# A change to a kernel

A Trainium2 kernel in raw Bass. Each change is traced through the code before it is run; then its result is given, and at the end why.

## The inputs

From the reference program:

~~~python
kernel_name = 'mk_xattn_ffn_d2_seqx_r4_91e8bc'
~~~

The reference program's inputs, by name, type and shape:

~~~text
x: float32 [4, 512, 512]
ctx_1024: float32 [4, 512, 256]
L0_xattn_in_proj_w: float32 [512, 256]
L0_xattn_conv_w: float32 [512, 1, 4]
L0_xattn_conv_b: float32 [512]
L0_xattn_x_proj_w: float32 [48, 512]
L0_xattn_dt_proj_w: float32 [512, 16]
L0_xattn_dt_proj_b: float32 [512]
L0_xattn_A_log: float32 [512, 16]
L0_xattn_D: float32 [512]
L0_ffn_Wr: float32 [512, 32]
L0_ffn_Wg: float32 [32, 512, 352]
L0_ffn_Wu: float32 [32, 512, 352]
L0_ffn_Wd: float32 [32, 352, 512]
L0_ffn_Wsg: float32 [512, 1408]
L0_ffn_Wsu: float32 [512, 1408]
L0_ffn_Wsd: float32 [1408, 512]
L0_ffn_Wse: float32 [512, 1]
L1_xattn_Wq: float32 [512, 512]
L1_xattn_bq: float32 [512]
L1_xattn_Wk: float32 [256, 512]
L1_xattn_bk: float32 [512]
L1_xattn_Wv: float32 [256, 512]
L1_xattn_bv: float32 [512]
L1_xattn_Wkv_dca: float32 [256, 1024]
L1_xattn_bkv_dca: float32 [1024]
L1_xattn_qn_w: float32 [32]
L1_xattn_qn_b: float32 [32]
L1_xattn_kn_w: float32 [32]
L1_xattn_kn_b: float32 [32]
L1_xattn_kn_dca_w: float32 [32]
L1_xattn_kn_dca_b: float32 [32]
L1_xattn_Wo: float32 [512, 512]
L1_xattn_bo: float32 [512]
L1_ffn_router_w: float32 [512, 32]
L1_ffn_router_bias: float32 [32]
L1_ffn_w_gate: float32 [32, 512, 256]
L1_ffn_w_up: float32 [32, 512, 256]
L1_ffn_w_down: float32 [32, 256, 512]
L1_ffn_sw_gate: float32 [512, 512]
L1_ffn_sw_up: float32 [512, 512]
L1_ffn_sw_down: float32 [512, 512]
~~~

## The kernel

This version passes the check below. Parts that the changes do not touch are left out, as marked.

~~~python
from contextlib import ExitStack
import numpy as np
import concourse.bass as bass
from concourse import mybir
F32 = mybir.dt.float32
BF16 = mybir.dt.bfloat16
I32 = mybir.dt.int32
ALU = mybir.AluOpType
ACT = mybir.ActivationFunctionType
AX_X = mybir.AxisListType.X
P = 128
B, S, H = 4, 512, 512
T = B * S
NT = T // P
# ... lines 15 to 21 left out
E = 32
# ... lines 23 to 27 left out
HALF = P // 2
NHALF1 = (T * K1 + E * (HALF - 1)) // HALF
NTILE1 = (NHALF1 + 1) // 2
NSLOT1 = NTILE1 * P
# ... lines 32 to 40 left out
NG = NH // HG
GW = HG * HD
ND = HG * DCA
# ... lines 44 to 50 left out
def hold(eng, sem, value, held):
    eng.wait_ge(sem, value)
    eng.sem_inc(held, 1)
class Pools:
    def __init__(self, nc, ctx):
        self.nc, self.ctx, self.sems, self.from0 = nc, ctx, [], []
    def sb(self, name, shape, dt=F32):
        return self.ctx.enter_context(self.nc.sbuf_tensor(name, shape, dt))
    def ps(self, name, shape):
        return self.ctx.enter_context(self.nc.psum_tensor(name, shape, F32))
# ... lines 61 to 66 left out
    def start_at_one(self):
        for i, s in enumerate(s for s in self.sems if s not in self.from0):
            (self.nc.gpsimd, self.nc.vector, self.nc.scalar, self.nc.sync)[i % 4].sem_inc(s, 1)
# ... lines 70 to 73 left out
def constants(nc, pl, c):
# ... lines 75 to 83 left out
    c["held"] = pl.sem("held")
    with ExitStack() as ctx, nc.Block() as block:
        own = lambda name, shape, dt=F32: ctx.enter_context(nc.sbuf_tensor(name, shape, dt))
        tri_all = own("tri_all", [P, P])
        idx_i = own("idx_i", [P, E], I32)
        tile_i = own("tile_i", [P, 3], I32)
        @block.gpsimd
        def _(pool):
# ... lines 92 to 96 left out
            pool.iota(idx_i[:, :], [[CAP, E]], base=1, channel_multiplier=0).then_inc(filled, 1)
            pool.iota(tile_i[:, :], [[1, 3]], base=0, channel_multiplier=3).then_inc(filled, 1)
            pool.wait_ge(filled, 7)
            pool.affine_select(out=c["ident"][:, :], in_=c["ident"][:, :], compare_op=ALU.not_equal, fill=1.0,
                               base=0, pattern=[[-1, P]], channel_multiplier=1).then_inc(made, 1)
            pool.affine_select(out=tri_all[:, :], in_=tri_all[:, :], compare_op=ALU.is_gt, fill=0.0,
                               base=0, pattern=[[1, P]], channel_multiplier=-1).then_inc(made, 1)
# ... lines 104 to 112 left out
def mamba_stage(nc, pl0, c, I, D, x):
    with ExitStack() as ctx:
        pl = Pools(nc, ctx)
        ctx.callback(pl.clear)
        RING = 4
        HB = TB // 2
# ... lines 119 to 153 left out
        sem = {n: pl.sem0("m_" + n) for n in (
            "win", "weights", "xin", "ctxin", "pad", "aexp", "aneg", "diag", "inproj", "xpadc", "conv", "u", "xproj",
            "xdc", "bcout", "bcin0", "bcin1", "bcin2", "bcin3", "dtmm", "abs", "relu", "exp", "onep", "corr", "ln",
            "soft", "dtsum", "dt", "du", "dA", "dBu", "scan", "hc", "dterm", "sum", "stats", "ve", "rs", "nb", "gate", "yz",
            "tr", "xadd", "zfill", "tap", "tapped")}
# ... lines 159 to 161 left out
        half = lambda h: slice(h * HB, (h + 1) * HB)
        FILLS = (T + P) // P + 1 + n_zero
        def convolved(b, t):
            return t + 1 if b == 0 else TB * b - HB + t + 1
        with nc.Block() as block:
# ... lines 167 to 206 left out
            def _(pool):
                def fill(i):
                    wide = bc(c["zeros"][:, :], 1, H // P)
                    if i <= (T + P) // P:
                        r = T + i * P
                        pool.dma_start(D["x0"][r:r + P, :].rearrange("p (c z) -> p c z", z=P), wide).then_inc(sem["zfill"], 16)
                    else:
                        r = (i - (T + P) // P - 1) * P
# ... lines 215 to 218 left out
                for it in range(N_IT):
# ... lines 220 to 223 left out
                    for h in range(2):
# ... lines 225 to 229 left out
                        pool.tensor_tensor(hc[:, it % 2, half(h), :], hs[:, it % 2, half(h), :],
# ... lines 231 to 233 left out
            def _(act):
# ... lines 235 to 292 left out
                def added(b, ts):
# ... lines 294 to 311 left out
                for it in range(N_IT):
                    b, n = it // NST, it % NST
                    if b > 0:
                        if n == 3:
                            added(b - 1, (0, 1))
                        if n == 4:
                            added(b - 1, (2, 3))
# ... lines 319 to 351 left out
            def _(dve):
# ... lines 353 to 416 left out
                def added(b, ts):
# ... lines 418 to 421 left out
                def core(it, halves=range(2)):
                    b, n, q = it // NST, it % NST, it % RING
                    dve.wait_ge(bcin[q], 32 * (it // RING + 1))
                    for h in halves:
                        if it > 0 or h > 0:
                            dve.wait_ge(sem["scan"], 2 * it + h)
                        dve.tensor_tensor(ps_b[:, :, :], du[:, b % 2, half(h), :], bc(bcst[:, q, 0, :], 1, HB), ALU.mult)\
# ... lines 429 to 433 left out
                        dve.tensor_tensor_scan(hs[:, it % 2, half(h), :].rearrange(flat),
                                               dA[:, it % 2, half(h), :].rearrange(flat),
# ... lines 436 to 461 left out
                added(B - 1, range(TB))
            @block.tensor
            def _(pe):
# ... lines 465 to 508 left out
                def turned(b, ls):
                    for lt in ls:
# ... lines 511 to 513 left out
                        elif b < B - 1:
# ... lines 515 to 583 left out
def select(dve, pause, step, ts, vals, m8, k, W, seg, gt, eq, cnt, cum):
# ... lines 585 to 593 left out
    step(dve.tensor_tensor(eq, vals, kth, ALU.is_equal))
    step(dve.tensor_reduce(cnt, gt, AX_X, ALU.add), wait=False)
# ... lines 596 to 600 left out
def route_stage(nc, c, I, D, x, L, route, ahead=None, out=None):
# ... lines 602 to 604 left out
    R = f"r{L}_"
# ... lines 606 to 609 left out
    with ExitStack() as ctx:
        pl = Pools(nc, ctx)
        ctx.callback(pl.clear)
        sb = lambda n, shape, dt=F32: pl.sb(R + n, shape, dt)
# ... lines 614 to 634 left out
        else:
# ... lines 636 to 639 left out
            base = sb("base", [P, E])
# ... lines 641 to 651 left out
        token_i = sb("token_i", [P, NT], I32)
# ... lines 653 to 655 left out
        if L == 1:
# ... lines 657 to 666 left out
            ti = sb("ti", [P, E], I32)
# ... lines 668 to 670 left out
            tei = sb("tei", [P, 3], I32)
# ... lines 672 to 678 left out
        sem = {n: pl.sem(R + n) for n in (
            "win", "winfirst", "wdin", "wrin", "stats", "ve", "rs", "xn", "tr", "xnT", "logits", "lgT", "back", "lg", "centred", "score", "gate",
            "chain", "sel", "pos", "idx", "idx0", "g", "u", "sg", "h", "down", "xadd", "eid", "eidout", "iota", "ones", "seg", "xout", "ahead")}
# ... lines 682 to 689 left out
        with nc.Block() as block:
            @block.sync
            def _(sp):
# ... lines 693 to 698 left out
                if L == 0:
# ... lines 700 to 703 left out
                    for b in range(B):
# ... lines 705 to 726 left out
                        if b == 2:
                            sp.wait_ge(sem["u"], 1 + B * FC)
                            load(A["row0"], D["xs0"][0:P, :])
# ... lines 730 to 736 left out
                else:
                    for a in range(2):
                        sp.dma_start(out[T + a * P:T + (a + 1) * P, :].rearrange("p (a z) -> p a z", z=P),
# ... lines 740 to 752 left out
            def _(pool):
# ... lines 754 to 762 left out
                pool.iota(token_i[:, :], [[P, NT]], base=1, channel_multiplier=1).then_inc(sem["iota"], 1)
# ... lines 764 to 766 left out
                for t in range(NT):
# ... lines 768 to 771 left out
                    for k in range(K):
# ... lines 773 to 777 left out
                        pool.indirect_dma_start(slots[:, :], bass.IndirectOffsetOnAxis(scat[:, t, k:k + 1], 0),
                                                xn[:, t, 0:XU], None, bounds_check=nslot - 1, oob_is_err=False)\
# ... lines 780 to 829 left out
            def _(dve):
# ... lines 831 to 837 left out
                def pause():
                    dve.sem_inc(c["held"], 1)
# ... lines 840 to 870 left out
                def slots_of(b, base1, between=None):
# ... lines 872 to 887 left out
                    for j in range(TB):
                        step(dve.tensor_tensor(hit[:, j, :, :], bc(slot[:, j, :], 1, K), bc(k8[:, j, 0:K], 2, E),
                                               ALU.is_equal), wait=j == TB - 1)
# ... lines 891 to 900 left out
                def first_slots(base1):
                    for t in range(TB):
# ... lines 903 to 907 left out
                        step(dve.tensor_tensor(one, bc(slot, 1, K), bc(kt[:, 0:K], 2, E), ALU.is_equal), wait=False)
# ... lines 909 to 936 left out
                dve.wait_ge(sem["iota"], 1 + 1)
# ... lines 938 to 945 left out
                else:
                    four = sb_[:, :, :].rearrange("p t (g i) -> p (t g) i", i=GR // 2)
                    for half in (range(0, NT // 2), range(NT // 2, NT)):
                        dve.wait_ge(sem["lg"], 1 + (half[-1] + 1) // TB)
                        at = slice(half[0], half[-1] + 1)
                        gat = slice(half[0] * GR, (half[-1] + 1) * GR)
# ... lines 952 to 963 left out
                        select(dve, pause, step, half, gs, m8, GSEL, GR, seg8, gm, geq, cnt, gcum)
                        step(dve.tensor_tensor(four[:, gat, :], four[:, gat, :],
                                               bc(gm[:, at, :].rearrange("p t g -> p (t g)"), 2, GR // 2), ALU.mult))
                        select(dve, pause, step, half, sb_, m8, K, E, seg, sel, eq, cnt, cum)
# ... lines 968 to 988 left out
                else:
                    step(dve.memset(ones_e[:, :], 1.0), wait=False)
                    step(dve.tensor_scalar(tf[:, :], ps_r[:, 0:E], 1.0, float(HALF - 1), ALU.max, ALU.add))
# ... lines 992 to 996 left out
                    step(dve.tensor_tensor(base[:, :], tcum[:, :], tf[:, :], ALU.subtract))
                    step(dve.tensor_scalar(base[:, :], base[:, :], float(HALF), 1.0, ALU.mult, ALU.add))
                    base1 = base
# ... lines 1000 to 1046 left out
            def _(pe):
                if L == 0:
                    pe.wait_ge(sem["wrin"], 1 + 16)
                def turn(b):
# ... lines 1051 to 1103 left out
                for b in range(B):
                    turn(b)
# ... lines 1106 to 1126 left out
def attention_tiles(pl, xnT, x):
# ... lines 1128 to 1136 left out
    a["row0"] = flat(3)[:, 0:XW]
# ... lines 1138 to 1163 left out
def expert_stage0(nc, c, I, D, x, A, first, xs):
    FR = F0 - 2 * P
    TILES = E // 2
    RING = 3
    XR = ROWS0
    HR = 3
    f3 = "p a b -> p (a b)"
    assert 2 * CAP == P
# ... lines 1172 to 1176 left out
    with ExitStack() as ctx:
        pl = Pools(nc, ctx)
        ctx.callback(pl.clear)
        W = first + [tile_views(pl.sb("e0_w2", [P, NT * XW]))]
        row = lambda t: A["row0"] if t == 0 else xs[:, t % XR, :]
# ... lines 1182 to 1186 left out
        yo = pl.sb("e0_yo", [P, RING, H])
        slot_i = pl.sb("e0_sloti", [P, TILES], I32)
        slot1 = pl.sb("e0_slot1", [P, TILES])
        spare_i = pl.sb("e0_sparei", [P, 1], I32)
        spare1 = pl.sb("e0_spare1", [P, 1])
# ... lines 1192 to 1196 left out
        dest = pl.sb("e0_dest", [P, RING, 1], I32)
# ... lines 1198 to 1212 left out
        sem = {n: pl.sem0("e0_" + n) for n in (
            "in0", "in1", "in2", "row0", "row1", "row2", "row3", "hin", "maskin", "tr", "xsT", "g", "u", "sg", "h", "htr", "hT",
            "down", "yo", "out", "preset", "iota", "named", "chosen", "rowed", "dest", "const", "ctxd", "meaned", "centred",
# ... lines 1216 to 1229 left out
        with nc.Block() as block:
            @block.sync
            def _(sp):
                def rows(t):
                    sp.dma_start(xs[:, t % XR, :], D["xs0"][t * P:(t + 1) * P, :]).then_inc(row_in[t % XR], 16)
                def fetch(t):
                    q = t % RING
                    if t >= RING:
                        sp.wait_ge(sem["down"], t - RING + 1)
                        sp.wait_ge(sem["dest"], t - RING + 1)
# ... lines 1240 to 1250 left out
            def _(pool):
                pool.iota(slot_i[:, :], [[P, TILES]], base=1, channel_multiplier=1).then_inc(sem["iota"], 1)
                pool.iota(spare_i[:, :], [[1, 1]], base=T + 1, channel_multiplier=1).then_inc(sem["iota"], 1)
                pool.memset(which[:, :], float(T + P)).then_inc(sem["const"], 1)
# ... lines 1255 to 1259 left out
                pool.affine_select(out=which[:, :], in_=which[:, :], compare_op=ALU.is_ge, fill=0.0, base=-CAP,
                                   pattern=[[0, 1]], channel_multiplier=1).then_inc(sem["iota"], 1)
                for m, top, width, span in ((mask_r, ND, HD, DCA), (mask_c, P, DCA, HD), (mask_b, P, HD, HD)):
                    pool.affine_select(out=m[0:top, :, :], in_=m[0:top, :, :], compare_op=ALU.is_ge, fill=0.0, base=0,
                                       pattern=[[-span, HG], [0, width]], channel_multiplier=1).then_inc(sem["const"], 1)
                for i, (m, top, width, span) in enumerate(((mask_r, ND, HD, DCA), (mask_c, P, DCA, HD), (mask_b, P, HD, HD))):
                    pool.wait_ge(sem["const"], 6 + i)
                    pool.affine_select(out=m[0:top, :, :], in_=m[0:top, :, :], compare_op=ALU.is_ge, fill=0.0, base=span - 1,
                                       pattern=[[span, HG], [0, width]], channel_multiplier=-1).then_inc(sem["const"], 1)
                def add(t):
                    pool.wait_ge(sem["yo"], t + 1)
                    if t > 0:
                        pool.wait_ge(sem["out"], 16 * t)
                    pool.indirect_dma_start(D["x0"][:, :], bass.IndirectOffsetOnAxis(dest[:, t % RING, 0:1], 0), yo[:, t % RING, :],
                                            None, bounds_check=2 * (T + P) - 1, oob_is_err=True, compute_op=ALU.add)\
# ... lines 1275 to 1296 left out
            def _(act):
# ... lines 1298 to 1302 left out
                def empty(t):
# ... lines 1304 to 1307 left out
                    act.wait_ge(sem["dest"], t + 1)
                    act.activation(yo[:, t % RING, :], ps_o[:, t % 2, :], ACT.Copy, scale=wrow[:, t % RING, :]).then_inc(sem["yo"], 1)
# ... lines 1310 to 1341 left out
            def _(dve):
# ... lines 1343 to 1355 left out
                def addressed(t):
# ... lines 1357 to 1360 left out
                    if t >= RING:
                        dve.wait_ge(sem["yo"], t - RING + 1)
                        dve.wait_ge(sem["out"], 16 * (t - RING + 1))
                    dve.scalar_tensor_tensor(out=mine[:, t % 2, :], in0=r[:, H + K0:H + 2 * K0], scalar=slot1[:, t:t + 1],
                                             in1=r[:, H:H + K0], op0=ALU.is_equal, op1=ALU.mult).then_inc(sem["named"], 1)
                    dve.scalar_tensor_tensor(out=pad[:, t % 2, :], in0=r[:, H + 2 * K0:H + 2 * K0 + 1], scalar=0.0,
                                             in1=spare1[:, :], op0=ALU.is_equal, op1=ALU.mult).then_inc(sem["named"], 1)
# ... lines 1368 to 1372 left out
                    dve.tensor_tensor(dest[:, q, :], row_f[:, t % 2, :], which[:, :], ALU.add).then_inc(sem["dest"], 1)
# ... lines 1374 to 1389 left out
                def head_in(name):
                    n = head_no[name]
                    landed(dve, name)
                    if n >= HR:
                        before = heads[n - HR]
                        landed(dve, (turn_of[before[0]], before[1]))
# ... lines 1396 to 1399 left out
                    dve.sem_inc(sem["cent"], 1)
# ... lines 1401 to 1431 left out
                dve.wait_ge(sem["iota"], 3)
                dve.tensor_copy(slot1[:, :], slot_i[:, :]).then_inc(sem["preset"], 1)
                dve.tensor_copy(spare1[:, :], spare_i[:, :]).then_inc(sem["preset"], 1)
# ... lines 1435 to 1469 left out
            def _(pe):
                half = lambda z: slice(z * CAP, (z + 1) * CAP)
# ... lines 1472 to 1480 left out
                def up(t):
# ... lines 1482 to 1485 left out
                    for ps, w, name in ((ps_g, "wg", "g"), (ps_u, "wu", "u")):
                        if t > 0:
                            pe.wait_ge(sem["sg"] if name == "g" else sem["h"], t)
                        for k in range(KH):
                            for z in range(2):
                                i = pe.matmul(ps[half(z), 0:F0], xsT[:, t % 2, k, half(z)], W[t % RING][w][:, z, k, :],
# ... lines 1492 to 1501 left out
                def down(t):
                    pe.wait_ge(sem["hT"], t + 1)
                    if t >= 2:
                        pe.wait_ge(sem["yo"], t - 1)
                    for f, m in chunks:
                        for z in range(2):
                            i = pe.matmul(ps_o[half(z), t % 2, :], hT[0:m, t % 2, f, half(z)], W[t % RING]["wd"][0:m, z, f, :],
# ... lines 1509 to 1511 left out
                def vacant(name):
                    assert number[name] == emitted[0], name
                    emitted[0] += 1
                    if number[name] >= 2:
                        pe.wait_ge(free[number[name] % 2], number[name] // 2)
                    return bank(name)
                def done(ins, name):
                    ins.then_inc(full[number[name] % 2], 1)
                def project(name, src, w, top=P):
                    at = vacant(name)
                    for k in range(KC):
                        i = pe.matmul(ps_a[0:top, at, :], src[k], w[:, k, :], start=k == 0, stop=k == KC - 1)
                    done(i, name)
                def key(j):
                    pe.wait_ge(sem["centred"], 2)
                    project(("K", j), [ctxT[:, k, j * P:(j + 1) * P] for k in range(KC)], wk)
                def turn_head(kind, j):
                    name = ("KDT" if kind == "KD" else "KT", j)
                    at = vacant(name)
                    n = head_no[kind, j]
                    pe.wait_ge(sem["hn"], n + 1)
                    top = B * DCA if kind == "KD" else P
                    for g in range(NG):
                        i = pe.transpose(ps_a[:, at, g * top:(g + 1) * top],
                                         hd[0:top, n % HR, g * HG:(g + 1) * HG, :].rearrange(f3), ident[0:top, 0:top])
                    done(i, name)
                def dca_key():
                    pe.wait_ge(sem["centred"], 4)
                    project(("KD", 0), [ctxd1[:, k, :, :].rearrange(f3) for k in range(KC)], wkd, B * DCA)
                def dca_value(a):
                    pe.wait_ge(sem["ctxd"], KC * HG)
                    project(("VD", a), [ctxd[:, k, 2 * a:2 * a + 2, :, :].rearrange("p b h s -> p (b h s)") for k in range(KC)], wvd)
                turn_rows(0)
                for t in range(TILES):
                    up(t)
                    if t + 1 < TILES:
                        turn_rows(t + 1)
                    if 1 <= t < 5:
                        key(t - 1)
                    if t == 5:
                        dca_key()
                    if 2 <= t < 6:
                        turn_head("K", t - 2)
                    if t == 6:
                        turn_head("KD", 0)
                        dca_value(0)
                    if t == 7:
                        dca_value(1)
                    turn_hidden(t)
                    down(t)
def expert_weights(sp, I, W, e, s, sem):
    for a, name in ((0, "wg1"), (1, "wu1")):
        sp.dma_start(W["wgu"][:, s, :, a * F1:(a + 1) * F1], I[name][bass.ds(e, 1), :, :]
                     .rearrange("o (p k) f -> p (o k) f", k=KH)).then_inc(sem, 16)
    sp.dma_start(W["wd"][:, s, :, :], I["wd1"][bass.ds(e, 1), :, :]
                 .rearrange("o (p c) n -> p (o c) n", c=F1 // P)).then_inc(sem, 16)
def expert_stage1(nc, c, I, D, x, ends, W, out):
    with ExitStack() as ctx:
        pl = Pools(nc, ctx)
        ctx.callback(pl.clear)
        NW = F1 // P
        RING = RING1
        OUT = 2 * RING
        assert E % RING == 0
        assert AHEAD == RING - 1
        wgu, wd = W["wgu"], W["wd"]
        assert OUT == 2 * RING
        GROUPS = -(-NTILE1 // RING)
        DQ = 32
        NQ = P // DQ
        RECW = 2 * K1 + 1
        xs = pl.sb("e1_xs", [P, 2, RING * NQ, P])
        rec = pl.sb("e1_rec", [P, 2, RING, XW - H])
        xsT = pl.sb("e1_xsT", [P, 2, KH, P])
        sg = pl.sb("e1_sg", [P, 2, F1])
        h = pl.sb("e1_h", [P, 2, F1])
        hT = pl.sb("e1_hT", [P, 2, NW, P])
        yo = pl.sb("e1_yo", [P, OUT, H])
        cgu = pl.sb("e1_cgu", [P, 2, KH, 2 * F1])
        cd = pl.sb("e1_cd", [P, 2, NW, H])
# ... lines 1592 to 1602 stand in the diff
        pad = pl.sb("e1_pad", [HALF, 2, 2])
        dest = pl.sb("e1_dest", [HALF, OUT, 2], I32)
        ps_g = pl.ps("e1_psg", [P, 2, 512])
        ps_h = pl.ps("e1_psh", [P, 2, 512])
        ps_o = pl.ps("e1_pso", [P, 2, 512])
        sem = {n: pl.sem("e1_" + n) for n in ("ids", "w0", "w1", "w2", "w3", "ready", "xsT", "gu", "sg", "h",
                                              "htr", "hT", "down", "yo", "added", "preset", "iota", "named", "chosen", "dest",
                                              "apart", "after", "cgu", "cd")}
        landed = [sem[f"w{s}"] for s in range(RING)]
        rows_in = [pl.sem0(f"e1_rows{r}") for r in range(2)]
        rec_in = [pl.sem0(f"e1_rec{r}") for r in range(2)]
        out_of = [pl.sem0(f"e1_out{lane}") for lane in range(2)]
        half = lambda s: slice(s * HALF, (s + 1) * HALF)
        ROUNDS = -(-NTILE1 // RING)
        LAST = NTILE1 - (ROUNDS - 1) * RING
# ... lines 1618 to 1624 stand in the diff
            def _(sp):
                sp.dma_start(ids[0:1, :], D["expert"][0:2 * NTILE1, :].rearrange("n o -> o n")).then_inc(sem["ids"], 16)
                def announce(s, turn):
                    hold(sp, landed[s], 1 + 48 * (turn + (1 if s >= AHEAD else 0)), c["held"])
                    sp.sem_inc(sem["ready"], 1)
                def refill(e, q):
                    last = sp.value_load(ends[0:1, bass.ds(e, 1)], min_val=0, max_val=NTILE1)
                    hold(sp, sem["down"], 1 + last, c["held"])
                    s = (q + RING - 1) % RING
                    expert_weights(sp, I, W, e + RING - 1, s, landed[s])
                for s in range(AHEAD):
                    announce(s, 0)
                with sp.Fori(0, E // RING - 1) as i:
                    for q in range(RING):
                        refill(i * RING + q, q)
                        announce((q + AHEAD) % RING, i + (1 if q > 0 else 0))
                refill(E - RING, 0)
                announce(AHEAD, E // RING - 1)
# ... lines 1643 to 1671 stand in the diff
                    for q in range(OUT):
                        add(i * OUT + q, q, i)
                for q in range(REST):
                    add((TURNS - 1) * OUT + q, q, TURNS - 1)
                pool.wait_ge(out_of[0], 16 * NTILE1)
                pool.wait_ge(out_of[1], 16 * NTILE1)
            @block.scalar
            def _(act):
                def gate(t, q):
                    act.wait_ge(sem["gu"], 1 + t + 1)
                    act.wait_ge(sem["h"], 1 + t)
                    act.activation(sg[:, q % 2, :], ps_g[:, q % 2, 0:F1], ACT.Silu).then_inc(sem["sg"], 1)
                def empty(t, q, first=False):
                    act.wait_ge(sem["down"], 1 + t + 1)
                    if not first:
                        act.wait_ge(sem["added"], 1 + t - OUT + 1)
# ... lines 1688 to 1695 stand in the diff
                def load_rec(row0, r):
                    act.dma_start(rec[:, r, :, 0:RECW], D["xs1"][bass.ds(row0, RING * P), H:H + RECW]
                                  .rearrange("(u p) w -> p u w", p=P)).then_inc(rec_in[r], 16)
                    act.dma_start(token[:, r, :, :], D["xs1"][bass.ds(row0, RING * P), H + 2 * K1:H + RECW + 1]
                                  .rearrange("(v p) w -> p v w", p=HALF)).then_inc(rec_in[r], 16)
                def copied(t, q):
                    e = act.value_load(ids[0:1, bass.ds(2 * t + 1, 1)], min_val=0, max_val=E - 1)
                    hold(act, sem["ready"], 1 + e + 1, c["held"])
# ... lines 1704 to 1713 stand in the diff
                    load_rows(r * RING * P, r)
                    load_rec(r * RING * P, r)
                act.wait_ge(sem["ids"], 1 + 16)
                copied(0, 0)
                copied(1, 1)
                for t in range(OUT):
                    gate(t, t)
                    if t > 1:
                        reload(t, t)
                    if t > 0:
# ... lines 1724 to 1729 stand in the diff
                    gate(OUT + q, q)
                    reload(OUT + q, q)
                    empty(OUT + q - 1, q - 1)
                    copied(OUT + q + 2, q)
                with act.Fori(2, TURNS - 1) as i:
                    for q in range(OUT):
                        gate(i * OUT + q, q)
                        reload(i * OUT + q, q)
                        empty(i * OUT + q - 1, q + OUT - 1)
                        copied(i * OUT + q + 2, q)
# ... lines 1740 to 1746 stand in the diff
                        copied(t + 2, q)
                empty(NTILE1 - 1, REST - 1)
            @block.vector
            def _(dve):
                def turned_rows(t, q, n, first=False):
                    if q % RING == 0:
                        dve.wait_ge(rows_in[q // RING % 2], 16 * NQ * n)
                    if not first:
                        dve.wait_ge(sem["gu"], 1 + t - 1)
                    part = slice(q % RING * NQ, (q % RING + 1) * NQ)
                    dve.transpose(xsT[:, q % 2, :, :].rearrange("p k (s j) -> p k s j", j=DQ),
                                  xs[:, q // RING % 2, part, :].rearrange("p s (i k) -> p k s i", k=KH)).then_inc(sem["xsT"], 1)
                def turned_hidden(t, q):
                    dve.wait_ge(sem["htr"], 1 + t + 1)
                    dve.tensor_copy(hT[:, q % 2, :, :], ps_h[:, q % 2, 0:NW * P].rearrange("p (c s) -> p c s", s=P))\
                       .then_inc(sem["hT"], 1)
                def product(t, q):
                    dve.wait_ge(sem["sg"], 1 + t + 1)
                    dve.tensor_tensor(h[:, q % 2, :], ps_g[:, q % 2, F1:], sg[:, q % 2, :], ALU.mult).then_inc(sem["h"], 1)
                def copied(t, q):
                    e = dve.value_load(ids[0:1, bass.ds(2 * t + 1, 1)], min_val=0, max_val=E - 1)
                    hold(dve, sem["ready"], 1 + e + 1, c["held"])
                    if not (isinstance(t, int) and t < 2):
                        dve.wait_ge(sem["down"], 1 + t - 1)
                    dve.tensor_copy(cd[:, q % 2, :, :], wd[:, bass.ds(e % RING, 1), :, :].rearrange("p o k n -> p (o k) n"))\
                       .then_inc(sem["cd"], 1)
                def addressed(t, q, n):
                    row = rec[:, q // RING, q % RING, :]
                    word = token[:, q // RING, q % RING * 2:q % RING * 2 + 2, 0]
                    if q % RING == 0:
                        dve.wait_ge(rec_in[q // RING], 32 * n)
                    if not (isinstance(t, int) and t < OUT):
                        dve.wait_ge(sem["yo"], 1 + t - OUT + 1)
                        dve.wait_ge(sem["added"], 1 + t - OUT + 1)
# ... lines 1781 to 1787 stand in the diff
                    dve.scalar_tensor_tensor(out=dest[:, q, :], in0=pad[:, q % 2, :], scalar=-1.0, in1=word,
                                             op0=ALU.add, op1=ALU.add).then_inc(sem["dest"], 1)
                def a_round(i, first=False, last=False):
                    for q in range(REST if last else OUT):
                        t = i * OUT + q
                        if not (last and q == REST - 1):
                            turned_rows(t + 1, q + 1, i + (q + 1) // OUT + 1)
                        if not (first and q == 0):
                            turned_hidden(t - 1, q + OUT - 1)
                        product(t, q)
# ... lines 1798 to 1810 stand in the diff
                copied(0, 0)
                a_round(0, first=True)
                with dve.Fori(1, TURNS - 1) as i:
                    a_round(i)
                a_round(TURNS - 1, last=True)
                turned_hidden(NTILE1 - 1, REST - 1)
            @block.tensor
            def _(pe):
                def expert_of(t):
                    e = pe.value_load(ids[0:1, bass.ds(2 * t, 1)], min_val=0, max_val=E - 1)
                    hold(pe, sem["ready"], 1 + e + 1, c["held"])
                    return e
                def up(t, q, e):
                    pe.wait_ge(sem["xsT"], 1 + t + 1)
                    pe.wait_ge(sem["cgu"], 1 + t + 1)
                    for k in range(KH):
                        for s in range(2):
                            w = cgu[:, q % 2, k, :] if s else wgu[:, bass.ds(e % RING, 1), k, :]
                            j = pe.matmul(ps_g[half(s), q % 2, :], xsT[:, q % 2, k, half(s)], w, start=k == 0, stop=k == KH - 1,
                                          tile_position=(0, s * HALF), skip_group_check=True)
                    j.then_inc(sem["gu"], 1)
                def turn_hidden(t, q):
                    pe.wait_ge(sem["h"], 1 + t + 1)
                    for a in range(NW):
                        j = pe.transpose(ps_h[:, q % 2, a * P:(a + 1) * P], h[:, q % 2, a:F1:NW], c["ident"][:, :])
                    j.then_inc(sem["htr"], 1)
                def down(t, q, first=False):
                    e = pe.value_load(ids[0:1, bass.ds(2 * t, 1)], min_val=0, max_val=E - 1)
                    pe.wait_ge(sem["hT"], 1 + t + 1)
                    pe.wait_ge(sem["cd"], 1 + t + 1)
                    if not first:
                        pe.wait_ge(sem["yo"], 1 + t - 1)
                    for a in range(NW):
                        for s in range(2):
                            w = cd[:, q % 2, a, :] if s else wd[:, bass.ds(e % RING, 1), a, :]
                            j = pe.matmul(ps_o[half(s), q % 2, :], hT[:, q % 2, a, half(s)], w, start=a == 0, stop=a == NW - 1,
                                          tile_position=(0, s * HALF), skip_group_check=True)
                    j.then_inc(sem["down"], 1)
                def a_round(i, first=False, last=False):
                    for q in range(LAST if last else RING):
                        t = i * RING + q
                        e = expert_of(t)
                        if not (first and q == 0):
                            turn_hidden(t - 1, q + RING - 1)
                        up(t, q, e)
                        if not (first and q == 0):
                            down(t - 1, q + RING - 1, first and q == 1)
                pe.wait_ge(sem["ids"], 1 + 16)
                a_round(0, first=True)
                with pe.Fori(1, ROUNDS - 1) as i:
                    a_round(i)
                a_round(ROUNDS - 1, last=True)
                turn_hidden(NTILE1 - 1, LAST - 1)
                down(NTILE1 - 1, LAST - 1)
def attention_stage(nc, c, I, D, x, A, ln1, wr1, bias1):
    NQ = NG * TB
    LEAD = 5
    NU = B * NQ
    KT = S2 - (TB - 1) * P
    XBK = 6
    SLOTS = TB
    f3 = "p a b -> p (a b)"
    order = [("XT", 0, 0), ("XT", 0, 1), ("Q", 0, 0), ("Q", 0, 1), ("XT", 0, 2), ("V", 0, 0), ("QT", 0, 0), ("Q", 0, 2),
             ("XT", 0, 3), ("V", 0, 1), ("QT", 0, 1), ("Q", 0, 3), ("V", 0, 2), ("QT", 0, 2), ("V", 0, 3), ("QT", 0, 3),
             ("M", 0, 0), ("M", 0, 1), ("AT", 0, 0)]
    for b in range(B):
        now = lambda *names: [(n, b, j) for n, j in names]
        old = lambda *names: [(n, b - 1, j) for n, j in names] if b > 0 else []
        new = lambda *names: [(n, b + 1, j) for n, j in names] if b + 1 < B else []
        late = lambda *names: now(*names) if b > 0 else []
        order += old(("PV", 3), ("DC", 3)) + now(("SD", 0)) + new(("K", 0))
        order += now(("SD", 1)) + new(("K", 1)) + late(("V", 0), ("V", 1))
        order += now(("M", 2)) + new(("KT", 0), ("K", 2)) + late(("V", 2))
        order += late(("V", 3)) + new(("KT", 1)) + now(("AT", 1)) + new(("K", 3), ("XT", 0)) + now(("PD", 0), ("SUM", 0))
        order += now(("PV", 0), ("DC", 0)) + new(("KT", 2), ("Q", 0))
        order += new(("XT", 1), ("KT", 3), ("Q", 1))
        order += now(("M", 3)) + new(("XT", 2), ("Q", 2), ("QT", 0))
        order += new(("XT", 3)) + now(("AT", 2)) + new(("Q", 3), ("QT", 1)) + now(("PD", 1), ("SUM", 1))
        order += now(("PV", 1), ("DC", 1)) + new(("QT", 2))
        order += old(("WO", 0)) + new(("QT", 3))
# ... lines 1891 to 1908 left out
    with ExitStack() as ctx:
        pl = Pools(nc, ctx)
        ctx.callback(pl.clear)
        sb = lambda n, shape, dt=F32: pl.sb("a_" + n, shape, dt)
        HR = 3
# ... lines 1914 to 1945 left out
        sem = {n: pl.sem0("a_" + n) for n in (
            "win", "wvin", "ctx0", "ctx1", "summed", "meaned", "vefirst", "rsfirst",
            "stats", "ve", "rs", "xn", "full0", "full1", "free0", "free1", "cent", "sq", "var", "root", "rstd", "hn",
            "sdmax", "sdsub", "sdexp", "sdsum", "sdinv",
            "pd", "zfill", "s1", "max", "s2", "exp", "add", "acc", "recip", "scaledo", "bias", "last", "lastve", "lastrs", "router")}
# ... lines 1951 to 1966 left out
        with nc.Block() as block:
            @block.sync
            def _(sp):
# ... lines 1970 to 1976 left out
                for j in range(TB):
                    sp.dma_start(x[:, j, :], D["x0"][j * P:(j + 1) * P, :]).then_inc(tile_in[j], 16)
                    sp.dma_start(acc[:, j, :], D["x0"][T + P + j * P:T + P + (j + 1) * P, :]).then_inc(tile_in[j], 16)
# ... lines 1980 to 1989 left out
                assert NSLOT1 % (B * P) == 0
                for b in range(B):
# ... lines 1992 to 1994 left out
                    with sp.Fori(0, NSLOT1 // (B * P)) as i:
                        slots = D["xs1"][bass.ds((b * (NSLOT1 // (B * P)) + i) * P, P), :]
# ... lines 1997 to 2002 left out
            def _(pool):
# ... lines 2004 to 2032 left out
                            .then_inc(sem["add"], 1)
# ... lines 2034 to 2036 left out
                        pool.wait_ge(sem["add"], TB * G + a + 1)
# ... lines 2038 to 2044 left out
                for b in range(1, B):
                    pool.wait_ge(xin[b], 16)
                    rows = D["x0"][T + P + b * S:T + P + (b + 1) * S, :].rearrange("(t p) h -> p t h", p=P)
                    pool.dma_start(x[:, b * TB:(b + 1) * TB, :], rows, accum_op=ALU.add).then_inc(xsum[b], 16)
                biased(0)
                for i in range(NU):
                    b, n, G = i // NQ, i % NQ, i // TB
# ... lines 2052 to 2079 left out
            def _(act):
# ... lines 2081 to 2090 left out
                def keys(b, j):
                    name = ("KT", b, j)
                    landed(act, name)
                    if b >= 2:
                        act.wait_ge(sem["s2"], HG * NQ * (b - 1))
# ... lines 2096 to 2128 left out
                def turned_d(b, g):
                    name = ("PD", b, g)
                    G = NG * b + g
                    half = slice(ND * (b % 2), ND * (b % 2) + ND)
# ... lines 2133 to 2135 left out
                    emptied(act.activation(pdT[half, G % 2, :], ps[half, bank(name), :], ACT.Copy), name)
# ... lines 2137 to 2167 left out
                for i in range(NU):
                    b, n = i // NQ, i % NQ
# ... lines 2170 to 2231 left out
            def _(dve):
# ... lines 2233 to 2272 left out
                def head_in(name):
                    h = head_no[name]
                    landed(dve, name)
                    if h >= HR:
                        before = head_order[h - HR]
                        landed(dve, (turn_of[before[0]], before[1], before[2]))
# ... lines 2279 to 2282 left out
                    dve.sem_inc(sem["cent"], 1)
# ... lines 2284 to 2300 left out
                def dca_scores(b, a):
# ... lines 2302 to 2313 left out
                    dve.sem_inc(sem["sdsub"], 1)
# ... lines 2315 to 2350 left out
                    dve.bn_stats(st1[:, j, :], x[:, b * TB + j, :]).then_inc(sem["last"], 1)
                def spread(b):
                    dve.wait_ge(sem["last"], 2 * TB * b + TB)
                    for j in range(TB):
                        dve.bn_aggr(ln1[:, b * TB + j, 0:2], st1[:, j, :]).then_inc(sem["last"], 1)
                    dve.wait_ge(sem["last"], 2 * TB * (b + 1))
# ... lines 2357 to 2394 left out
                for i in range(NU):
                    b, n = i // NQ, i % NQ
# ... lines 2397 to 2504 left out
            def _(pe):
                ident = c["ident"]
                emitted = [0]
                def room(name):
                    assert number[name] == emitted[0], (name, order[emitted[0]])
# ... lines 2510 to 2578 left out
                def turn_d(b, g):
                    name = ("PD", b, g)
                    at = room(name)
                    half = ND * (b % 2)
                    pe.wait_ge(sem["pd"], b + 1)
                    for j in range(TB):
                        i = pe.matmul(ps[half:half + ND, at, j * P:(j + 1) * P], sd[:, j, g, :], ident[:, :],
                                      start=True, stop=True, skip_group_check=True, tile_position=(0, half))
                    done(i, name)
                def scores(i):
                    if i >= NU:
                        return
                    b, g, j = i // NQ, i % NQ // TB, i % TB
# ... lines 2592 to 2607 left out
                def shifted_scores(i):
                    b, g, a = i // NQ, i % NQ // TB, i % TB
# ... lines 2610 to 2648 left out
                def weigh_d(b, g):
                    name = ("DC", b, g)
                    at = room(name)
                    half = slice(ND * (b % 2), ND * (b % 2) + ND)
                    taken(pe, ("PD", b, g))
                    done(pe.matmul(ps[:, at, :], dv[half, b // 2, g, :], pdT[half, (NG * b + g) % 2, :], start=True, stop=True), name)
# ... lines 2655 to 2679 left out
                for i in range(NU):
                    b, n = i // NQ, i % NQ
# ... lines 2682 to 2769 left out
def program(nc, I, out, upto=9):
    with ExitStack() as ctx:
        pl = Pools(nc, ctx)
        D = {"bc": nc.dram_tensor("bc_rows", (B * 2 * NST, S), F32).ap(),
             "xs0": nc.dram_tensor("slots_in0", (NSLOT0, XW), F32).ap(),
             "xs1": nc.dram_tensor("slots_in1", (NSLOT1, XW), F32).ap(),
             "x0": nc.dram_tensor("x_after0", (2 * (T + P), H), F32).ap(),
             "expert": nc.dram_tensor("tile_expert", (3 * P, 1), I32).ap()}
# ... lines 2778 to 2781 left out
        scat0 = pl.sb("scat0", [P, NT, K0], I32)
# ... lines 2783 to 2785 left out
        with ExitStack() as held:
            shared = Pools(nc, held)
            xnT0 = shared.sb("r0_xnT", [P, B, KH, S])
            A = attention_tiles(shared, xnT0, x)
            with ExitStack() as early:
                held0 = Pools(nc, early)
# ... lines 2792 to 2805 left out
        if upto >= 5:
            route1 = {"ln": ln1, "wr": wr1, "bias": bias1, "scat": pl.sb("scat1", [P, NT, K1], I32), "ends": pl.sb("ends", [1, 1 + E], I32)}
# ... lines 2808 to 2813 left out
        with nc.Block() as block:
            @block.sync
            def _(sp):
                sp.dma_start(out[0:T, :].rearrange("(t p) h -> p t h", p=P), x[:, :, :]).then_inc(stored, 16)
                sp.wait_ge(stored, 16)
def layouts(a):
    f = np.ascontiguousarray
    col = lambda v: f(v.reshape(TB, P).T)
    i = {"x": f(a["x"].reshape(T, H)), "ctxT": f(a["ctx_1024"].reshape(T, DM).T),
         "in_projT": f(a["L0_xattn_in_proj_w"].T), "x_projT": f(a["L0_xattn_x_proj_w"].T),
         "dt_projT": f(a["L0_xattn_dt_proj_w"].T), "conv_w": f(a["L0_xattn_conv_w"].reshape(H, CONV)),
# ... lines 2825 to 2839 left out
    i["bvcols"] = f(np.concatenate([i["bkv"][0, H:].reshape(NG, P).T, i["bkvd"][0, H:].reshape(NG, P).T], 1))
# ... lines 2841 to 2843 left out
def kernel(**inputs):
# ... lines 2845 to 2848 left out
    I = {k: nc.dram_tensor("in_" + k, v.shape, mybir.dt.from_np(v.dtype), kind="ExternalInput").ap()
         for k, v in host.items()}
    out = nc.dram_tensor("out_x", (T + 2 * P, H), F32, kind="ExternalOutput").ap()
    program(nc, I, out)
    r = run_bass_kernel_spmd(nc, [{"in_" + k: v for k, v in host.items()}], core_ids=[0])
    return r.results[0]["out_x"][0:T].reshape(B, S, H)
~~~

## The check

Each version is built for the chip and then run in the instruction-level simulator with its race detector on. The run must end, and the outputs must be finite and agree with the reference within bounds. A version can fail by a data race, a semaphore race, a deadlock, NaN or inf, wrong values, a read of memory that it has not written, or a refusal by the build. The simulator fills memory that was never written with NaN and refuses most reads of bytes that still belong to an earlier tile.

## Change 1, to the kernel above

~~~diff
--- before.py
+++ after.py
@@ -1592,11 +1592,13 @@
         ids = pl.sb("e1_ids", [1, 2 * NTILE1], I32)
         slot_i = pl.sb("e1_sloti", [P, NTILE1], I32)
         slot1 = pl.sb("e1_slot1", [P, NTILE1])
-        spare_i = pl.sb("e1_sparei", [P, 2], I32)
-        spare1 = pl.sb("e1_spare1", [P, 2])
+        spare_i = pl.sb("e1_sparei", [P, 4], I32)
+        spare1 = pl.sb("e1_spare1", [P, 4])
         apart = pl.sb("e1_apart", [1, 2 * NTILE1], I32)
         after_i = pl.sb("e1_afteri", [1, 2 * NTILE1], I32)
         after = pl.sb("e1_after", [1, 2 * NTILE1], I32)
+        within_i = pl.sb("e1_withini", [1, NTILE1], I32)
+        within = pl.sb("e1_within", [1, NTILE1], I32)
         token = pl.sb("e1_token", [HALF, 2, RING * 2, 2])
         mine = pl.sb("e1_mine", [P, 2, K1])
         wrow = pl.sb("e1_wrow", [P, OUT, 1])
@@ -1618,7 +1620,7 @@
         assert 1 < LAST <= RING
         TURNS = -(-NTILE1 // OUT)
         REST = NTILE1 - (TURNS - 1) * OUT
-        assert 1 < REST <= OUT and NTILE1 % RING == 0
+        assert 1 < REST <= OUT and NTILE1 % RING == 0 and OUT % 2 == 0
         pl.start_at_one()
         with nc.Block() as block:
             @block.sync
@@ -1643,29 +1645,40 @@
             @block.gpsimd
             def _(pool):
                 pool.iota(slot_i[:, :], [[P, NTILE1]], base=1, channel_multiplier=1).then_inc(sem["iota"], 1)
-                pool.iota(spare_i[:, :], [[HALF, 2]], base=T + 1, channel_multiplier=1).then_inc(sem["iota"], 1)
-                pool.iota(after_i[:, :], [[16, NTILE1], [16, 2]], base=-16, channel_multiplier=0).then_inc(sem["iota"], 1)
-                pool.wait_ge(sem["after"], 1 + 1)
+                pool.iota(spare_i[:, :], [[HALF, 4]], base=T + 1, channel_multiplier=1).then_inc(sem["iota"], 1)
+                pool.iota(after_i[:, :], [[32, NTILE1 // 2], [32, 2], [0, 2]], base=-32, channel_multiplier=0).then_inc(sem["iota"], 1)
+                pool.iota(within_i[:, :], [[32, NTILE1 // 2], [0, 2]], base=0, channel_multiplier=0).then_inc(sem["iota"], 1)
+                pool.wait_ge(sem["after"], 1 + 2)
+                def scatter(q, s):
+                    pool.indirect_dma_start(out[:, :], bass.IndirectOffsetOnAxis(dest[:, q, s:s + 1], 0), yo[half(s), q, :], None,
+                                            bounds_check=T + 2 * P - 1, oob_is_err=True, compute_op=ALU.add)\
+                        .then_inc(out_of[q % 2], 16)
                 def add(t, q, turn):
-                    head = isinstance(turn, int) and turn == 0 and q == 0
-                    landed_before = 16 * OUT * turn + 16 * q
+                    own, other = out_of[q % 2], out_of[1 - q % 2]
+                    early = isinstance(turn, int) and turn == 0 and q < 3
+                    own_before = 16 * OUT * turn + 32 * (q // 2)
+                    others_before = 16 * OUT * turn + 32 * ((q + 1) // 2)
                     hold(pool, sem["yo"], 1 + t + 1, c["held"])
-                    for s in range(2):
-                        if head and s == 0:
-                            before = None
-                        elif (head and s == 1) or (isinstance(turn, int) and turn == 0 and q == 1 and s == 0):
-                            before = 16
-                        else:
-                            before = pool.value_load(after[0:1, bass.ds(2 * t + s, 1)], min_val=16, max_val=16 * NTILE1)
-                        if before is not None:
-                            hold(pool, out_of[1 - s], before, c["held"])
-                        if not head:
-                            hold(pool, out_of[s], landed_before, c["held"])
-                            if s == 1:
-                                pool.sem_inc(sem["added"], 1)
-                        pool.indirect_dma_start(out[:, :], bass.IndirectOffsetOnAxis(dest[:, q, s:s + 1], 0), yo[half(s), q, :], None,
-                                                bounds_check=T + 2 * P - 1, oob_is_err=True, compute_op=ALU.add)\
-                            .then_inc(out_of[s], 16)
+                    if early:
+                        if q > 1:
+                            hold(pool, own, own_before, c["held"])
+                        if q > 0:
+                            hold(pool, other, others_before, c["held"])
+                    else:
+                        apart_first = pool.value_load(after[0:1, bass.ds(2 * t, 1)], min_val=32, max_val=16 * NTILE1)
+                        hold(pool, own, own_before, c["held"])
+                        hold(pool, other, apart_first, c["held"])
+                    if not (isinstance(turn, int) and turn == 0 and q < 2):
+                        pool.sem_inc(sem["added"], 1)
+                    scatter(q, 0)
+                    if early:
+                        hold(pool, own, own_before + 16, c["held"])
+                    else:
+                        apart_second = pool.value_load(after[0:1, bass.ds(2 * t + 1, 1)], min_val=32, max_val=16 * NTILE1)
+                        hold(pool, other, apart_second, c["held"])
+                        first_landed = pool.value_load(within[0:1, bass.ds(t, 1)], min_val=32, max_val=16 * NTILE1)
+                        hold(pool, own, first_landed, c["held"])
+                    scatter(q, 1)
                 for q in range(OUT):
                     add(q, q, 0)
                 with pool.Fori(1, TURNS - 1) as i:
@@ -1688,8 +1701,8 @@
                     act.wait_ge(sem["dest"], 1 + t + 1)
                     act.activation(yo[:, q % OUT, :], ps_o[:, q % 2, :], ACT.Copy, scale=wrow[:, q % OUT, :])\
                        .then_inc(sem["yo"], 1)
-                def load_rows(row0, r):
-                    for a in range(NQ):
+                def load_rows(row0, r, pieces=range(NQ)):
+                    for a in pieces:
                         act.dma_start(xs[a * DQ:(a + 1) * DQ, r, :, :],
                                       D["xs1"][bass.ds(row0, RING * P), a * P:(a + 1) * P].rearrange("(s j) c -> j s c", j=DQ))\
                            .then_inc(rows_in[r], 16)
@@ -1704,10 +1717,15 @@
                     act.activation(cgu[:, q % 2, :, :], wgu[:, bass.ds(e % RING, 1), :, :].rearrange("p o k n -> p (o k) n"),
                                    ACT.Copy).then_inc(sem["cgu"], 1)
                 def reload(t, q):
-                    if q % RING == RING - 2:
+                    place = q % RING
+                    if place == RING - 2:
                         hold(act, sem["xsT"], 1 + t + 2, c["held"])
-                        load_rows((t + RING + 2) * P, q // RING)
-                    if q % RING == 1:
+                        load_rows((t + RING + 2) * P, q // RING, (0, 1))
+                    if place == RING - 1:
+                        load_rows((t + RING + 1) * P, q // RING, (2,))
+                    if place == 0:
+                        load_rows((t + RING) * P, 1 - q // RING, (3,))
+                    if place == 1:
                         hold(act, sem["dest"], 1 + t - 1, c["held"])
                         load_rec((t + RING - 1) * P, 1 - q // RING)
                 for r in range(2):
@@ -1724,6 +1742,7 @@
                         empty(t - 1, t - 1, first=True)
                     copied(t + 2, t)
                 gate(OUT, 0)
+                reload(OUT, 0)
                 empty(OUT - 1, OUT - 1, first=True)
                 copied(OUT + 2, 0)
                 for q in range(1, OUT):
@@ -1740,7 +1759,7 @@
                 for q in range(REST):
                     t = (TURNS - 1) * OUT + q
                     gate(t, q)
-                    if q == 1:
+                    if q < 2:
                         reload(t, q)
                     empty(t - 1, q + OUT - 1)
                     if q < REST - 2:
@@ -1781,7 +1800,7 @@
                     dve.scalar_tensor_tensor(out=mine[:, q % 2, :], in0=row[:, K1:2 * K1], scalar=slot1[:, bass.ds(t, 1)],
                                              in1=row[:, 0:K1], op0=ALU.is_equal, op1=ALU.mult).then_inc(sem["named"], 1)
                     dve.scalar_tensor_tensor(out=pad[:, q % 2, :], in0=word, scalar=0.0,
-                                             in1=spare1[0:HALF, :], op0=ALU.is_equal, op1=ALU.mult)\
+                                             in1=spare1[0:HALF, q % 2 * 2:q % 2 * 2 + 2], op0=ALU.is_equal, op1=ALU.mult)\
                        .then_inc(sem["named"], 1)
                     dve.wait_ge(sem["named"], 1 + 2 * (t + 1))
                     dve.tensor_reduce(wrow[:, q, :], mine[:, q % 2, :], AX_X, ALU.add).then_inc(sem["chosen"], 1)
@@ -1798,13 +1817,15 @@
                         addressed(t, q, i + 1)
                         if not (last and q == REST - 1):
                             copied(t + 1, q + 1)
-                dve.wait_ge(sem["iota"], 1 + 3)
+                dve.wait_ge(sem["iota"], 1 + 4)
                 dve.tensor_copy(slot1[:, :], slot_i[:, :]).then_inc(sem["preset"], 1)
                 dve.tensor_copy(spare1[:, :], spare_i[:, :]).then_inc(sem["preset"], 1)
                 dve.wait_ge(sem["ids"], 1 + 16)
                 dve.tensor_tensor(apart[:, 1:], ids[:, 1:], ids[:, 0:2 * NTILE1 - 1], ALU.not_equal).then_inc(sem["apart"], 1)
                 dve.wait_ge(sem["apart"], 1 + 1)
-                dve.scalar_tensor_tensor(out=after[:, 1:], in0=apart[:, 1:], scalar=16.0, in1=after_i[:, 1:],
+                dve.scalar_tensor_tensor(out=after[:, 1:], in0=apart[:, 1:], scalar=32.0, in1=after_i[:, 1:],
+                                         op0=ALU.mult, op1=ALU.add).then_inc(sem["after"], 1)
+                dve.scalar_tensor_tensor(out=within[:, :], in0=apart[:, 1::2], scalar=16.0, in1=within_i[:, :],
                                          op0=ALU.mult, op1=ALU.add).then_inc(sem["after"], 1)
                 dve.wait_ge(sem["preset"], 1 + 2)
                 turned_rows(0, 0, 1, first=True)
~~~

### Trace

1. Hunks in order.
 - `spare_i`/`spare1` grow from 2 to 4 columns. `within_i`/`within` `[1, NTILE1]` int32 are new.
 - An assert gains `OUT % 2 == 0`.
 - Pool: the `spare_i` and `after_i` iotas change and a `within_i` iota is added. The wait on "after" goes to 1 + 2. `add` puts both scatters of a tile on `out_of[q % 2]`, and "added" is raised from tile 2 on.
 - Activation: `load_rows` takes `pieces`. `reload` spreads four pieces over places RING-2, RING-1 and 0, with new calls at tile OUT and at q = 0 of the last turn.
 - Vector: `spare1` columns are chosen by `q % 2`. "iota" is waited to 1 + 4. `after` uses 32.0, and `within` is computed with a second increment of "after".

2. Sizes. `sem` holds w0..w3 and `landed` indexes `range(RING)`, so RING can be at most 4. `place == RING - 2`, `RING - 1`, 0 and 1 are distinct at RING 4, so OUT = 8. K1 is not printed: K1 = 2, 4 or 8 gives NTILE1 = 48, 80 or 144, each a multiple of 8 (REST = 8). The old code already read the record group at `t + RING - 1` in the last turn at q = 1, which also needs REST = 8.

3. The `out_of` counts. Tiles of t's parity before t number t//2, each adding 32. `own_before = 16*OUT*turn + 32*(q//2)`: t = 2 gives 32, t = 3 gives 32, t = 13 (turn 1, q 5) gives 128 + 64 = 192 = 32*6. `others_before`: t = 1 gives 32 and t = 2 gives 32. At the end each lane holds 32 * NTILE1/2 = 16*NTILE1, which is the value of the two final waits.

4. The tables. `after_i[2t+s] = -32 + 32*(t//2) + 32*(t%2)`: t = 3 gives 32 and others_before is 64; t = 4 gives 32 against 64; t = 13 gives 192 against 224. So the table is everything on the other lane except tile t-1, and `32 * apart` adds tile t-1. `within[t] = 32*(t//2) + 16*apart[2t+1]`, since `apart[:, 1::2]` yields NTILE1 odd entries, all written by `apart[:, 1:]`. Minimum values at t = 3 are 32, as `min_val=32` says. The maximum is 16*NTILE1 at the last tile. `after[0]` stays unwritten and is never loaded, because t < 3 takes the `early` branch.

5. Can two scatters in flight add to one output row? Number the halves 2t and 2t+1.
 - 2t against 2t-1: different experts wait for the full other lane; the same expert means distinct tokens.
 - 2t against 2t-2 with ids[2t] = ids[2t-1] ≠ ids[2t-2]: the second scatter of t-1 was held by `first_landed`, so 2t-2 has already landed.
 - 2t+1 against 2t: `within` adds 16 exactly when they differ.
 - 2t+1 against tile t-1: if ids differ, `apart_second` asks for the whole lane. If equal, the first half's condition and the previous bullet cover it.
 - Tile t against t-2 or older: `hold(pool, own, own_before)`, and t-3 is in the table's base value.
 Tiles 0 to 2 wait for everything: tile 0's second half for 16; tile 1 for other 32, then own 16; tile 2 for 32 and 32, then own 48.

6. Padding rows are where same-expert halves could still collide, for example a tail of halves made only of padding. Destinations are T + 64*j + p with j = `q % 2 * 2` + s. Tile t uses j 0,1 or 2,3 by parity, so its own halves and tile t-1's are disjoint, and t-2 has landed. The largest is T + 255, the bound `T + 2 * P - 1`. Rows T to T+255 are initialised by the `for a in range(2)` DMA. The slice is `[HALF, 2]`, matching `word` and `pad`.

7. Could a count on a lane be met by the wrong DMA? The Trainium skill on DMA warns that two in-flight DMAs on one semaphore can fill an intermediate count. `first_landed` at v+16 is waited when only the first scatter of the tile is in flight, because v was held before it was issued. The next own wait is v+32, which needs both. The other lane is asked for either v, already reached before t-1 issued, or v+32, both complete. No partial count is used while two are in flight.

8. "added". At tile t ≥ 2 the increment follows own_before and the other-lane hold, so tiles 0..t-2 have landed, and the count is t-1. A consumer at tile u asks for u-OUT+1 increments, reached when Pool is at tile u-OUT+2, where tile u-OUT has landed. For u = 8: one increment, at tile 2, after own ≥ 32 on lane 0, so tile 0 has landed. Pool at tile 2 needs only `yo` of tile 2, so no cycle forms with OUT = 8. `yo` and `dest` reuse both go through this wait.

9. Producers of the tables. Pool increments "iota" four times and Vector waits 1 + 4. Vector increments "after" twice, once per table, and Pool waits 1 + 2. `apart` is guarded by "apart" before both readers. The iota patterns have N/2*2*2 = 2N and N/2*2 = N elements. Zero steps are already used in printed `affine_select` patterns, and strided slices stand in `h[:, q % 2, a:F1:NW]`. The operands are SBUF int32 on partition 0.

10. Row loading. t = 2: hold xsT ≥ 5, so tiles 0..3 are transposed; pieces 0,1 of tile 8 into region 0. t = 3: row (3+5) = 8, region 0, piece 2. t = 4: row 8, region 1-1 = 0, piece 3. t = 6 and 7: tile 12, region 1. t = 8: the added `reload(OUT, 0)` loads row 12, region 1, piece 3. In the loop q = 0 finishes the previous turn's group; in the last turn `q < 2` does so for tile N-4. Each fill still adds 64, and Vector waits for 64*n. Region 1 has TURNS fills, matching the last n = TURNS.

11. Does a late piece race or stall? Pieces 2 and 3 are issued on Activation after the hold at place 2, so the region's old readers are finished. Vector waits for tile 8's rows in its t = 7 trip, while Activation issues piece 3 after `gate(4)`, which needs only "gu" and "h" of earlier tiles. The next fill starts only after Vector has passed its wait.

12. Build side. Pool makes three `value_load`s per tile instead of two, each used at once. Holds per steady tile remain five. Space grows by a few hundred bytes up to about 1.2 KiB per partition; the full total cannot be formed from the printed lines.

13. Nothing found fails. The riskiest new access is the second scatter of a tile whose halves belong to different experts, closed by `hold(pool, own, first_landed, c["held"])`. The padding rows are closed by the four `spare1` columns. Remaining doubt lies in registers and space. The forecast is a pass.

Verdict before the run: it passes the check (chance of passing: 86 in 100).

### Result

The version passed the check. It also gave the right result on a Trainium2 chip.

## Why change 1 passed

A near version failed with a data race:

~~~text
RaceCondition: Single-core race (core 0)
READ(out_x) without proper synchronization with prior op WRITE(out_x) that updates e1_out0 to 2192, but this READ only waited on e1_out0 >= 2176 since its last clear or decrement (4644 increments before that are not counted). Both are SDMA packets (numbered per (queue, engine) ring, over the whole run, in the order their producers registered them): prior is packet #533 on SWDGE queue 0 (qPoolDynamic) engine 5; current is packet #535 on SWDGE queue 0 (qPoolDynamic) engine 5: same ring (engine 5), but no packet from #533 up to (not including) #535 carries DMB, and a bit on the later packet itsel [cut]
[cut]
~~~

From that version to this one:

~~~diff
--- before.py
+++ after.py
@@ -1593,6 +1593,6 @@
         slot_i = pl.sb("e1_sloti", [P, NTILE1], I32)
         slot1 = pl.sb("e1_slot1", [P, NTILE1])
-        spare_i = pl.sb("e1_sparei", [P, 2], I32)
-        spare1 = pl.sb("e1_spare1", [P, 2])
+        spare_i = pl.sb("e1_sparei", [P, 4], I32)
+        spare1 = pl.sb("e1_spare1", [P, 4])
         apart = pl.sb("e1_apart", [1, 2 * NTILE1], I32)
         after_i = pl.sb("e1_afteri", [1, 2 * NTILE1], I32)
@@ -1646,5 +1646,5 @@
             def _(pool):
                 pool.iota(slot_i[:, :], [[P, NTILE1]], base=1, channel_multiplier=1).then_inc(sem["iota"], 1)
-                pool.iota(spare_i[:, :], [[HALF, 2]], base=T + 1, channel_multiplier=1).then_inc(sem["iota"], 1)
+                pool.iota(spare_i[:, :], [[HALF, 4]], base=T + 1, channel_multiplier=1).then_inc(sem["iota"], 1)
                 pool.iota(after_i[:, :], [[32, NTILE1 // 2], [32, 2], [0, 2]], base=-32, channel_multiplier=0).then_inc(sem["iota"], 1)
                 pool.iota(within_i[:, :], [[32, NTILE1 // 2], [0, 2]], base=0, channel_multiplier=0).then_inc(sem["iota"], 1)
@@ -1801,5 +1801,5 @@
                                              in1=row[:, 0:K1], op0=ALU.is_equal, op1=ALU.mult).then_inc(sem["named"], 1)
                     dve.scalar_tensor_tensor(out=pad[:, q % 2, :], in0=word, scalar=0.0,
-                                             in1=spare1[0:HALF, :], op0=ALU.is_equal, op1=ALU.mult)\
+                                             in1=spare1[0:HALF, q % 2 * 2:q % 2 * 2 + 2], op0=ALU.is_equal, op1=ALU.mult)\
                        .then_inc(sem["named"], 1)
                     dve.wait_ge(sem["named"], 1 + 2 * (t + 1))
~~~

Where it could most easily break is between the first scatter of a tile and the previous tile's first half when both have the same expert. There `after` leaves out tile t-1, so `hold(pool, other, apart_first, c["held"])` orders nothing between them. Real rows are then distinct tokens, and padding rows must differ by address. The line that does it is `in1=spare1[0:HALF, q % 2 * 2:q % 2 * 2 + 2]`, fed by `[[HALF, 4]]`: even tiles use T to T+127, odd tiles T+128 to T+255.

In the near version both parities used the same two columns. Its message names a write to `out_x` that brings e1_out0 to 2192 and a read that waited for 2176. 2176 is 32 * 68, so the writer is the first scatter of tile 136. The reader is likely the first scatter of tile 137: its table value is -32 + 32*68 + 32 = 2176 with equal experts, and one packet lies between #533 and #535. Both add to rows T+p. Tile 136's second scatter also waits for 2176 but pads to T+64+p. The rule is on the Trainium skill's DMA page: an accumulate reads its destination and writes it later, so another accumulate on those bytes must wait for its semaphore; the message shows the checker enforcing it.

The trace in hindsight. The forecast was right. Step 6 decided it: padding halves of one expert are the only same-row case that no semaphore covers, and j 0,1 against 2,3 separates them. Step 5 holds for real tokens. Recounted: tile 13 gives own 192 and table 192 against 224; the last tile's table tops out at 2304 = 16 * 144; the holds per tile are five before and after. Step 12 has one false phrase, "each used at once": `apart_first` is loaded, then `hold(pool, own, own_before, c["held"])` runs before its use. Step 2 left K1 open among 2, 4 and 8; the message's 2192 on one lane requires 144 tiles. Its REST = 8 rested partly on that guess. The pass settles the doubt on registers and space.

To carry over. When waits between accumulating scatters are relaxed because their real rows are distinct, check that the padding rows also differ for every pair that may now be in flight together, across neighbouring tiles as well as within one.
